# A change to a kernel

A Trainium2 kernel in Tile. Each change is traced through the code before it is run; then its result is given, and at the end why.

## The inputs

From the reference program:

~~~python
kernel_name = 'mk_gnn_resnorm_d1_gnn_r8_608c05'
~~~

The reference program's inputs, by name, type and shape:

~~~text
x: float32 [6250, 256]
src: int32 [200000]
dst: int32 [200000]
L0_gnn_W_gc: float32 [256, 256]
L0_gnn_b_gc: float32 [256]
L0_gnn_W_res: float32 [256, 256]
L0_gnn_b_res: float32 [256]
L0_gnn_Wg: float32 [256, 64]
L0_gnn_bg: float32 [64]
L0_gnn_w1: float32 [64, 256, 512]
L0_gnn_b1: float32 [64, 512]
L0_gnn_w2: float32 [64, 512, 256]
L0_gnn_b2: float32 [64, 256]
L0_gnn_gamma: float32 [256]
L0_gnn_beta: float32 [256]
~~~

## The kernel

This version passes the check below. Parts that the changes do not touch are left out, as marked.

~~~python
from contextlib import ExitStack
import concourse.bass as bass
import concourse.tile as tile
from concourse import mybir
from concourse.bass import ds
from concourse.masks import make_identity
from concourse._compat import with_exitstack
F32 = mybir.dt.float32
F32R = mybir.dt.float32r
BF16 = mybir.dt.bfloat16
FP16 = mybir.dt.float16
I32 = mybir.dt.int32
# ... lines 13 to 16 left out
PSUM = bass.MemoryType.PSUM
# ... lines 18 to 22 left out
N = 6250
TP = 125
NT = N // TP
D = 256
H = 512
E = 64
# ... lines 29 to 31 left out
NE = 200000
NGR = 1568
NGU = -(-NE // 128)
WIN = 128
# ... lines 36 to 57 left out
SYNCED = mybir.DependencyInfo(mybir.DependencyClass.Sync, mybir.DependencyReason.DATA)
def _node(g):
    return N * min(1.0, g * 128 / NE) ** 2
def _plan():
# ... lines 62 to 72 left out
    while 16.0 + 1.03 * (pe + (NGU - g) * 0.265) < (NGU - g) * 1.6:
        best = None
        for w in range(2, 11):
            for k in range(1, 12):
                n = 1
                while fits(g, k, w, n + 1):
# ... lines 79 to 84 left out
                if best is None or c / (n * k) < best[0]:
                    best = (c / (n * k), k, w, n)
        _, k, w, n = best
        dense.append((g, k, w, n))
# ... lines 89 to 91 left out
    while g < NGU:
        k = 1
        while g + k < NGU and span(g, k + 1) <= WIN:
            k += 1
        gather.append((g, k))
        g += k
    return dense, gather, pe
DENSE, GATHER, DENSE_PE = _plan()
GD = GATHER[0][0]
ND = len(DENSE)
WMAX = max(c[2] for c in DENSE)
NPM = -(-max(c[3] for c in DENSE) // 8) * 8
NC = ND + len(GATHER)
LG = -(-GD // 32) * 32
LANES = 36
APART = [c[1] * 128 * (N * max(_node(c[0]), 0.5)) ** 0.5 >= NE for c in DENSE]
# ... lines 108 to 112 left out
def gnn_moe_kernel(ctx, tc, x_in, src, dst, bases, nexts, firsts, parts, lasts, W_gc, b_gc, W_res, b_res, Wg, bg, w1, b1, w2, b2,
                   gamma, beta, out):
    nc = tc.nc
    V, S, G, T = nc.vector, nc.scalar, nc.gpsimd, nc.tensor
    def floor_div(o, v, by):
        V.tensor_scalar(o, v, 1.0 / by, 0.5 / by - 0.5, op0=ALU.mult, op1=ALU.add)
        V.tensor_scalar(o, o, MAGIC, MAGIC, op0=ALU.add, op1=ALU.subtract)
    def node_rows(ap, t0, n):
        return ap[t0 * TP:(t0 + n) * TP, :].rearrange("(t p) d -> p t d", p=TP)
    def node_dma(eng, to_sbuf, tile_ap, rows):
        for a, b in ((0, 112), (112, TP)):
            if to_sbuf:
                eng.dma_start(out=tile_ap[a:b], in_=rows[a:b])
            else:
                eng.dma_start(out=rows[a:b], in_=tile_ap[a:b])
    def bcast_rows(ap, n):
        return ap.rearrange("(o d) -> o d", o=1).to_broadcast([n, ap.shape[0]])
    def f32(ap):
        return ap.bitcast(F32)
    dram = ctx.enter_context(tc.tile_pool(name="dram", bufs=1, space=DRAM))
# ... lines 133 to 135 left out
    x_dram = dram.tile([N, D], F32, name="x_dram")
    mis_dram = dram.tile([128, NGR], F32, name="mis_dram")
    y_dram = dram.tile([2 * N + 128 * COLS, D], F32, name="y_dram")
    const = ctx.enter_context(tc.tile_pool(name="const", bufs=1))
# ... lines 140 to 145 left out
    for a in range(0, NT * WMAX, 128):
        b = min(a + 128, NT * WMAX)
        V.tensor_scalar(iota_h[:, a:b, :], iota_f[:, :b - a, None].to_broadcast([128, b - a, 2]), float(a), None,
                        op0=ALU.add)
    iota_2 = const.tile([128, 128, 2], BF16, name="iota_2")
    V.tensor_copy(iota_2, iota_f[:, :, None].to_broadcast([128, 128, 2]))
# ... lines 152 to 154 left out
    top = const.tile([TP, NT, 2], F32, name="top")
    topi = const.tile([TP, NT, 2], U32, name="topi")
    bsum = const.tile([TP, D], F32, name="bsum")
    wgate = const.tile([128, 2, E], F32, name="wgate")
    bgate = const.tile([TP, E], F32, name="bgate")
    with tc.tile_pool(name="edges", bufs=1) as ep, ExitStack() as later:
# ... lines 161 to 166 left out
        places = ep.tile([ND, NPM], I32, name="places")
# ... lines 168 to 174 left out
        for c, (g0, k, w, n) in enumerate(DENSE):
            a = g0
            while a < g0 + k * n:
# ... lines 178 to 180 left out
                cuts.append((a, b, w))
                a = b
        def pairs(t, c0, n, m):
            return t[:, c0:c0 + n].rearrange("p (c r) -> p c r", r=2)[:, :, None, :] \
                .to_broadcast([128, n // 2, m, 2])
        def hot_pairs(o, t, c0, n, m):
            V.tensor_tensor(o, pairs(t, c0, n, m),
                            iota_2[:, None, :m, :].to_broadcast([128, n // 2, m, 2]), ALU.is_equal)
# ... lines 189 to 194 left out
        with tc.tile_pool(name="late", bufs=1) as lp, tc.tile_pool(name="both", bufs=2) as bp, \
                tc.tile_pool(name="deg", bufs=1) as dp, tc.tile_pool(name="hot", bufs=2) as hp, \
# ... lines 197 to 215 left out
            G.dma_start(out=first, in_=firsts.to_broadcast([128, NC]))
            base = dp.tile([128, GD], F32, name="base")
            G.dma_start(out=base, in_=bases.to_broadcast([128, GD]))
            V.memset(key[:, GD - 1:], 0.0)
            part = dp.tile([128, 2, ND], F32, name="part")
            G.dma_start(out=part, in_=parts.rearrange("p (k c) -> p k c", k=2))
            G.dma_start(out=okc, in_=lasts.to_broadcast([128, ND]))
            G.dma_start(out=following[:, :GD], in_=nexts.to_broadcast([128, GD]))
            state = {}
            def load(t):
                if t < NT and t % 2 == 0:
                    state[t] = ld.tile([TP, 2, D], F32, name="f", bufs=3)
                    node_dma(nc.sync, True, state[t], node_rows(x_in, t, 2))
# ... lines 229 to 238 left out
            for c, (g0, k, w, n) in enumerate(DENSE):
                if c == ND - 1 or DENSE[c + 1][2] != w:
                    G.memset(wide[:, DENSE[a][0]:g0 + k * n], float(w - 1))
                    wides.append((DENSE[a][0], g0 + k * n, w))
                    S.activation(rows_w[:, 0, a:c + 1], ones[:, a:c + 1], AF.Copy, scale=float(w - 1))
                    a = c + 1
            for a, c in ((0, APART.index(True)), (APART.index(True), ND)):
                assert all(APART[c:]) or not any(APART[a:c])
                S.activation(rows_w[:, 2, a:c], ones[:, a:c], AF.Copy, scale=float(APART[a]))
            S.activation(rows_w[:, 1, :], rows_w[:, 0, :], AF.Copy, scale=-1.0, bias=float(WIN - 1))
# ... lines 249 to 257 left out
            for k, values in enumerate((LOW, HIGH)):
                c = 0
                while c < NC:
                    m = 1
                    while c + m < NC and values[c + m] == values[c]:
# ... lines 263 to 290 left out
            run = dp.tile([128, NC], F32, name="run")
            neg = dp.tile([128, NC], F32, name="neg")
            def windows():
                V.tensor_scalar(first, first, float(N), None, op0=ALU.min)
                V.tensor_tensor_scan(run, ones[:, :NC], first, 0.0, op0=ALU.mult, op1=ALU.max)
                V.tensor_copy(base_i, run[0:1, :])
                G.tensor_scalar(neg, run, -1.0, None, op0=ALU.mult)
                G.memset(shift, 0.0)
                G.tensor_tensor(shift[:, 1:ND], run[:, :ND - 1], run[:, 1:ND], ALU.subtract)
                G.tensor_tensor(shift[:, ND:NC], run[:, ND:NC], run[:, ND - 1:NC - 1], ALU.subtract)
                G.tensor_scalar(shift, shift, pidx, None, op0=ALU.add)
                V.tensor_tensor(pos, part[:, 0, :], first[:, :ND], ALU.subtract)
                G.tensor_tensor(okc, okc, first[:, :ND], ALU.subtract)
                G.tensor_tensor(okc, okc, rows_w[:, 0, :], ALU.add)
                G.tensor_tensor(part[:, 1, :], part[:, 1, :], part[:, 0, :], ALU.subtract)
            def off_parts():
                V.tensor_tensor(away[:, 0, :], part[:, 1, :], rows_w[:, 0, :], ALU.is_gt)
                V.tensor_tensor(away[:, 1, :], part[:, 1, :], rows_w[:, 2, :], ALU.is_lt)
                V.tensor_add(away[:, 0, :], away[:, 0, :], away[:, 1, :])
            def off_windows():
                V.tensor_scalar(away[:, 1, :], okc, float(WIN - 1), None, op0=ALU.is_gt)
                V.tensor_tensor(away[:, 2, :], run[:, :ND], first[:, :ND], ALU.is_gt)
            def off_limits():
                V.tensor_tensor(limits[:, 0, :], limits[:, 0, :], run[0:1, :], ALU.is_gt)
                V.tensor_tensor(limits[:, 1, :], limits[:, 1, :], run[0:1, :], ALU.is_lt)
                V.tensor_reduce(off_place, limits.rearrange("p k c -> p (k c)"), AX.X, ALU.max)
            def placed():
# ... lines 318 to 322 left out
                V.tensor_copy(places, pp[:, :NPM])
            CG = 32
            degp = ps_deg.tile([128, 2 * NT], F32, name="degp")
            def turned(t):
# ... lines 327 to 331 left out
                S.copy(state["fT", t], pt)
            def project(t):
# ... lines 334 to 339 left out
                S.copy(hx[:, t % 2, :], pr)
                if t % 2:
                    node_dma(nc.sync, False, hx[:, :, D:], node_rows(r_dram, t - 1, 2))
                    node_dma(nc.sync, True, f32(hrow[:, t - 1:t + 1, D:2 * D]), hx[:, :, :D])
            dstf = lp.tile([128, NGR], F32, name="dstf", tag="dst")
            mf = lp.tile([128, NGR], F32, name="mf", tag="b")
            masks = {
# ... lines 347 to 349 left out
                22: lambda: S.activation(kd, unfit, AF.Copy, accum_out=nmis[:, 0:1]),
                23: lambda: S.activation(mf[:, :GD], unfit, AF.Copy, scale=-4.0 * FAR, bias=4.0 * FAR),
                26: lambda: V.tensor_scalar(past, keyg, 0.0, None, op0=ALU.is_ge),
                29: lambda: V.scalar_tensor_tensor(fit, keyg, float(WIN), past, op0=ALU.is_lt, op1=ALU.mult),
                30: lambda: S.activation(past, fit, AF.Copy, accum_out=nmis[:, 1:2]),
                31: lambda: S.activation(mf[:, GD:], fit, AF.Copy, scale=FAR),
                33: lambda: G.dma_start(out=mis_dram, in_=mf),
            }
            off = [(S.activation, (keyg[:, g0 - GD:g0 - GD + k], dstf[:, g0:g0 + k], AF.Identity),
                    neg[:, ND + c:ND + c + 1]) for c, (g0, k) in enumerate(GATHER)]
            YR = 2 * N // 128
            def zero_rows(r, n):
                nc.sync.dma_start(out=y_dram[0:128 * YR, :].rearrange("(p r) d -> p r d", p=128)[:, r:r + n, :],
                                  in_=zeros[:, None, :D].to_broadcast([128, n, D]))
            turned(0)
            for i in range(NGR // CG):
# ... lines 366 to 370 left out
                if i == 2:
# ... lines 372 to 374 left out
                    for g, h, w in wides:
                        S.activation(wide[:, g:h], hi_b[:, g:h], AF.Copy, scale=0.5 * w)
                    G.dma_start(out=dstf, in_=dst)
                    windows()
                if i == 3:
                    nc.sync.dma_start(out=bsum, in_=bcast_rows(b_gc, TP))
                    nc.sync.dma_start(out=bres, in_=bcast_rows(b_res, TP))
                    nc.sync.dma_start(out=wgate, in_=Wg.rearrange("(k p) d -> p k d", p=128))
                    nc.sync.dma_start(out=bgate, in_=bcast_rows(bg, TP))
                if i == 8:
                    G.tensor_tensor(bsum, bsum, bres, ALU.add)
# ... lines 386 to 405 left out
                if i % 6 == 0 and 6 <= i <= 42:
                    r = i // 6 * 7
                    nc.scalar.dma_start(out=z_dram[0:6272, :].rearrange("(p r) d -> p r d", p=128)[:, r - 7:r, :],
                                        in_=zeros[:, None, :].to_broadcast([128, 7, D + 2]))
# ... lines 410 to 412 left out
                if i == 7:
                    S.activation(keyg[:, NGU - GD:], dstf[:, NGU:], AF.Copy)
                if i == NGR // CG - 1:
                    S.activation(kd[:, :1], ones[:, :1], AF.Sqrt)
# ... lines 417 to 423 left out
            S.activation(s_out, s_out, AF.Sqrt)
# ... lines 425 to 427 left out
            V.reciprocal(s_out, s_out)
# ... lines 429 to 437 left out
            T.transpose(pdm, dmax.to_broadcast([TP, 128]), ident[:TP, :TP])
# ... lines 439 to 444 left out
        with tc.tile_pool(name="xs", bufs=1) as xs, tc.tile_pool(name="hotg", bufs=2) as hg, \
                tc.tile_pool(name="res", bufs=1) as rsp, tc.tile_pool(name="rows", bufs=1) as rp, \
                tc.tile_pool(name="hotc", bufs=2) as hc, tc.tile_pool(name="cnt", bufs=1) as cp, \
                tc.tile_pool(name="ps_c", bufs=4, space=PSUM) as ps_c, \
                tc.tile_pool(name="ps_s", bufs=1, space=PSUM) as ps_s, \
                tc.tile_pool(name="ps_g", bufs=2, space=PSUM) as ps_g:
            counts = [cp.tile([128, NT, WIN], F32R, name=f"counts{i}") for i in range(2)]
            for i, t0, clear in [(0, t0, c) for t0, c in zip(range(0, NT - 10, 10), (V, G, V, G))] + \
                    [(1, t0, G) for t0 in range(0, NT, 10)]:
                clear.memset(f32(counts[i][:, t0:t0 + 10, :]), 0.0)
            NR = 8
            ring = []
            for i in range(NR):
                r = rp.tile([128, 2 * D + 2], F32R, name=f"r{i}")
                G.memset(f32(r[:, 2 * D:2 * D + 1]), 1.0)
                G.memset(f32(r[:, 2 * D + 1:]), 0.0)
                ring.append(r)
            def fetch(r, idx):
                G.indirect_dma_start(out=f32(r[:, :2 * D]), out_offset=None, in_=h_dram[:, :],
                                     in_offset=bass.IndirectOffsetOnAxis(ap=idx, axis=0))
            def add_rows(pg, r, hot, first, last):
                T.matmul(pg, hot, r[:, D:], start=first, stop=False)
                T.matmul(pg[:, :D], hot, r[:, :D], start=False, stop=last)
            def rows_of(col, name):
                to = rsp.tile([WIN, WIN], F32, name=name)
                V.tensor_scalar(to, iota_f, shift[:, col:col + 1], None, op0=ALU.is_equal)
                return to
            def sums_done(res, c):
                row = nc.values_load(base_i[0:1, c:c + 1], engines=(SP_E,), min_val=0, max_val=N,
# ... lines 474 to 480 stand in the diff
                    S.activation(hrow[:, u, :D], f32(hrow[:, u, D:2 * D]), AF.Copy, scale=s_out[:, u:u + 1])
                for u in (t - 1, t):
                    V.scalar_tensor_tensor(hrow[:, u, D:2 * D], f32(hrow[:, u, D:2 * D]), s_out[:, u:u + 1],
                                           f32(hrow[:, u, :D]), op0=ALU.mult, op1=ALU.subtract)
                if t % 5 == 4 or t % 10 == 5:
                    n = 6 if t % 10 == 5 else 4
                    node_dma(nc.sync, False, f32(hrow[:, t + 1 - n:t + 1, :2 * D]), node_rows(h_dram, t + 1 - n, n))
            def left_edges():
                V.tensor_sub(nmis[:, 0:1], nmis[:, 0:1], nmis[:, 1:2])
                V.tensor_add(nmis[:, 0:1], nmis[:, 0:1], held_by)
                V.tensor_sub(nmis[:, 0:1], nmis[:, 0:1], okd)
                pn = banks[1][0:1, :128]
                T.transpose(pn, nmis[:, 0:1], ident)
                spare = xs.tile([TP, 2], F32, name="s_in")
                nm, again = spare[0:1, 0:1], spare[0:1, 1:2]
                V.tensor_reduce(nm, pn, AX.X, ALU.max)
                V.tensor_scalar(again, nm, 1.0, off_place, op0=ALU.add, op1=ALU.max)
                V.tensor_scalar(again, again, 1.0, None, op0=ALU.min)
                V.tensor_copy(redo, again)
                V.tensor_scalar(nm, nm, 1.0, float(NGU), op0=ALU.add, op1=ALU.mult)
                V.tensor_scalar(nm, nm, float(NGU), None, op0=ALU.min)
                V.tensor_copy(some, nm)
            groups = [(c, j, i) for c, (g0, k, w, n) in enumerate(DENSE) for j in range(n) for i in range(k)]
            KB = 2
            hots, los = {}, {}
            def lo_of(q):
                if q * PAIRS < GD:
                    live["between"] = True
                    los[q] = hc.tile([128, PAIRS // 2, 128, 2], BF16, name="lo")
                    hot_pairs(los[q], lo_b, q * PAIRS, PAIRS, 128)
            def hot_of(q):
                if q >= len(cuts):
                    return
                live["between"] = True
                a, b, w = cuts[q]
                e, m = a - a % 2, NT * w
                n = b + b % 2 - e
                hot = hc.tile([128, n * m], BF16, name="hotk", bufs=KB, padded_shape=[128, NT * LANES])
                hot = hot.rearrange("p (c j r) -> p c j r", j=m, r=2)
                V.tensor_tensor(hot, pairs(key, e, n, m), iota_h[:, None, :m, :].to_broadcast([128, n // 2, m, 2]),
                                ALU.is_equal)
                for g in range(a, b):
                    hots[g] = hot[:, (g - e) // 2, :, (g - e) % 2]
            def count(g):
                c, j, i = groups[g]
                g0, k, w, n = DENSE[c]
                if i == 0:
                    live["pc"] = ps_c.tile([128, 512], F32, name="pc")
                r = g % PAIRS
                pc = live["pc"][:, :NT * w]
                T.matmul(pc, los[g // PAIRS][:, r // 2, :, r % 2], hots.pop(g), start=(i == 0),
                         stop=(i == k - 1))
                if g % PAIRS == 1:
                    lo_of(g // PAIRS + 1)
                if g == cuts[cut_of[g]][1] - 1:
                    hot_of(cut_of[g] + KB)
                if i == k - 1:
                    if j % 8 == 0:
# ... lines 539 to 560 stand in the diff
                    live["between"] = False
            def multiply(c, t):
                sm, by = banks[c % 2][:, :D + 2], counts[c % 2][:TP, t, :]
                T.matmul(sm, by, hrow[:, t, D:], start=(t == 0), stop=False)
                T.matmul(sm[:, :D], by, hrow[:, t, :D], start=False, stop=(t == NT - 1))
                if c and t == 9:
                    live["over"] = rows_of(c, "overd")
                if c and t == 25:
                    T.matmul(sm, live["over"], ends_met["dense"], start=False, stop=False)
                if t == NT - 1:
                    res = rsp.tile([WIN, D + 2], F32, name="resd")
                    S.activation(res, sm, AF.Copy, scale=okc[:, c:c + 1])
                    ends_met["dense"] = res
                    if c < ND - 1:
                        sums_done(res, c)
            def last_rows():
                pw, res = banks[(ND - 1) % 2][:, :D + 2], ends_met["dense"]
                T.matmul(pw, rows_of(ND, "overd"), ends_met["gather"], start=True, stop=True)
                V.tensor_tensor(res, pw, res, ALU.add)
                sums_done(res, ND - 1)
            made = {"below": 0, "above": NT, "gathered": len(GATHER)}
            def x_load(rows_z, rows_r, n):
                z = xs.tile([TP, 2, D + 2], F32, name="z")
                xr = xs.tile([TP, 2, D], F32, name="xr2")
                node_dma(nc.sync, True, z[:, :n, :], rows_z)
# ... lines 586 to 600 stand in the diff
                        T.transpose(bank[:, (2 * u + k) * TP:(2 * u + k + 1) * TP], xr[:, u, k * 128:(k + 1) * 128],
                                    ident[:TP, :TP])
                xT = xs.tile([128, 4 * TP], F32, name="xT", bufs=1)
                S.copy(xT[:, :2 * n * TP], bank[:, :2 * n * TP])
                return xT
            def x_logits(bank, xT, n):
                for u in range(n):
                    for k in range(2):
                        T.matmul(bank[:TP, u * E:(u + 1) * E], xT[:, (2 * u + k) * TP:(2 * u + k + 1) * TP],
# ... lines 610 to 624 stand in the diff
                    t0 = made["below"]
                    made["below"] += 2
                elif made["above"] - above >= 2:
                    made["above"] -= 2
                    t0 = made["above"]
                else:
                    return
                live["x"] = (t0, *x_load(node_rows(z_dram, t0, 2), node_rows(r_dram, t0, 2), 2))
            def x_step(c, t):
                bank = banks[(c + 1) % 2]
                twice = c >= ND - 2
# ... lines 636 to 653 stand in the diff
                    return n * (0.18 + k * (0.09 + 0.035 * w)) + 4.0
                lo_of(0)
                made_of = 1
                for q in range(KB):
                    hot_of(q)
                    halves(made_of)
                    made_of += 2
                S.activation(counts[0][:, NT - 10:, :], iota_f[:, None, :].to_broadcast([128, 10, WIN]), AF.Copy, scale=0.0)
                g, n = 0, DENSE[0][1] * DENSE[0][3]
                for g in range(n):
                    yield of_one_hots(0) / n, lambda g=g: count(g)
                    if g % 4 == 3:
                        yield 1.0, lambda t=made_of: halves(t)
                        made_of += 2
                for c in range(ND):
                    todo, us = {}, 0.0
                    if c < ND - 1:
                        g0, k, w, n = DENSE[c + 1]
                        us = max(0.021 + 0.0208 * w, (of_one_hots(c + 1) - 12.6) / (n * k),
                                 (n * (0.2 + w * 0.03) + 5.0 - 12.6) / (n * k))
                        for j in range(n):
                            todo.setdefault(1 + j * 42 // n, []).extend(range(g0 + j * k, g0 + j * k + k))
                    for t in range(NT):
                        for g in todo.get(t, []):
                            yield us, lambda g=g: count(g)
                        if c == 0 and t % 2 == 0 and made_of < NT:
                            yield 1.0, lambda t=made_of: halves(t)
# ... lines 681 to 693 left out
            def hot_rows(n):
                if n >= len(rows):
                    return
                live["between"] = True
# ... lines 698 to 700 left out
                V.tensor_tensor(hot[:, :m, :], keyg[:, g - GD:g - GD + m, None].to_broadcast([128, m, WIN]),
                                iota_f[:, None, :].to_broadcast([128, m, WIN]), ALU.is_equal)
                for u in range(m):
                    batch[n + u] = (hot[:, u, :], n + m if u == 0 else None)
            def gather(n):
                i, g = rows[n]
                g0, k = GATHER[i]
                if g == g0:
                    live["pg"] = ps_g.tile([WIN, D + 2], F32, name="pg")
                hot, further = batch.pop(n)
                if further is not None:
                    hot_rows(further)
                top = i == len(GATHER) - 1
                add_rows(live["pg"], ring[n % NR], hot, g == g0, top and g == g0 + k - 1)
                if n + NR < len(rows):
                    fetch(ring[n % NR], srcg[:, rows[n + NR][1] - GD:rows[n + NR][1] - GD + 1])
                if g == g0 and not top:
                    live["overg"] = rows_of(ND + i + 1, "overg")
                if g == g0 + k - 1:
                    if not top:
                        T.matmul(live["pg"], live["overg"], ends_met["gather"], start=False, stop=True)
                    res = rsp.tile([WIN, D + 2], F32, name="resg")
                    S.copy(res, live["pg"])
# ... lines 724 to 731 left out
            for us, run in work:
                run()
                now += us
                while n < len(rows) and now > LEAD + n * every:
# ... lines 736 to 743 left out
            ge = later.enter_context(tc.tile_pool(name="gen", bufs=1))
# ... lines 745 to 747 left out
            with tc.For_i(0, n_groups, 1) as gi:
                ends = ge.tile([128, 2], F32, name="ends")
                nc.sync.dma_start(out=ends[:, 0:1], in_=mis_dram[:, ds(gi, 1)])
                G.dma_start(out=ends[:, 1:2], in_=dst[:, ds(gi, 1)])
# ... lines 752 to 762 left out
                nc.sync.dma_start(out=sidx, in_=src[:, ds(gi, 1)])
                pe = ps_c.tile([128, 2, 128], F32, name="pe", tag="pc", padded_shape=[128, 2, 256])
                for k in range(2):
                    T.transpose(pe[:, k, :], ends[:, k:k + 1].to_broadcast([128, 128]), ident)
                low = ge.tile([128, 2], F32, name="low")
                V.tensor_reduce(low[:, 0:1], pe[:, 0, :], AX.X, ALU.min)
                V.tensor_reduce(low[:, 1:2], pe[:, 1, :], AX.X, ALU.max)
                num = ge.tile([128, 1], F32, name="num")
                V.tensor_sub(num, low[:, 1:2], low[:, 0:1])
                V.tensor_scalar(num, num, float(WIN), 0.0, op0=ALU.add, op1=ALU.max)
                floor_div(num, num, WIN)
                numi = ge.tile([1, 1], I32, name="numi")
                V.tensor_copy(numi, num[0:1, :])
                start = ge.tile([128, 1], F32, name="start")
                V.tensor_copy(start, low[:, 0:1])
                n_win = nc.values_load(numi, min_val=0, max_val=N // WIN + 1,
                                       skip_runtime_bounds_check_because="counted from the node numbers")
                with tc.For_i(0, n_win, 1):
                    at = ge.tile([128, 1], F32, name="at")
                    V.tensor_sub(at, ends[:, 0:1], start)
                    zi = ge.tile([128, 1], I32, name="zi")
                    V.tensor_scalar(zi, pidx, start, None, op0=ALU.add)
                    pg = ps_g.tile([WIN, D + 2], F32, name="pg")
                    fetch(ring[0], sidx)
                    hot = hg.tile([128, WIN], F32R, name="hot_e", tag="hot", padded_shape=[128, HB * WIN])
                    V.tensor_scalar(hot, iota_f, at, None, op0=ALU.is_equal)
                    add_rows(pg, ring[0], hot, True, True)
                    res = rsp.tile([WIN, D + 2], F32, name="res_e", tag="resg")
                    S.copy(res, pg)
                    add_to_nodes(res, zi)
                    V.tensor_scalar(start, start, float(WIN), None, op0=ALU.add)
            with tc.For_i(0, NT, 1) as ti:
# ... lines 795 to 805 stand in the diff
            left_over = (made["below"], made["above"])
    ones = ctx.enter_context(tc.tile_pool(name="onepool", bufs=1)).tile([128, 128], F32, name="ones")
    V.memset(ones, 1.0)
    b1T = ctx.enter_context(tc.tile_pool(name="b1pool", bufs=1)).tile([128, 4, E], F32, name="b1T")
    xpool = ctx.enter_context(tc.tile_pool(name="xpool", bufs=1))
    x = xpool.tile([TP, NT, D], F32, name="x")
    rpool = ctx.enter_context(tc.tile_pool(name="route", bufs=1))
    ids = rpool.tile([128, COLS], I32, name="ids")
    dest = rpool.tile([128, COLS], I32, name="dest")
    gates = rpool.tile([TP, 2, NT], F32, name="gates")
    c0 = rpool.tile([TP, D], F32, name="c0")
    order = rpool.tile([1, E], I32, name="order")
    nleft = rpool.tile([1, 1], I32, name="nleft")
    tile_b = rpool.tile([TP, NT], BF16, name="tile_b")
    digit = rpool.tile([TP, 2], F32, name="digit")
    past = rpool.tile([TP, 2, NT], F32, name="past")
    blk = rpool.tile([TP, 2, NT], F32, name="blk")
    inb = rpool.tile([TP, 2, NT], BF16, name="inb")
    valid = rpool.tile([TP, 2, NT], F32, name="valid")
    first_of = rpool.tile([TP, E], F32, name="first_of")
    dump8 = rpool.tile([128, FULL], F32, name="dump8")
    rtp = tc.tile_pool(name="rt", bufs=1)
    rt = rtp.__enter__()
    ones_b = rt.tile([128, 128], BF16, name="ones_b")
    G.memset(ones_b, 1.0)
    upto_b = rt.tile([128, 128], BF16, name="upto_b")
# ... lines 832 to 837 left out
    for g, n in zip(going, (NA, NB)):
        S.activation(g, iota_f[:TP, None, :n].to_broadcast([TP, E, n]), AF.Copy, scale=0.0, bias=1.0)
        S.activation(g[:, :, 0:1], iota_f[:TP, :E, None], AF.Copy, scale=0.0)
# ... lines 841 to 856 left out
    G.tensor_copy(number, pidx[:E].to_broadcast([E, 128]))
# ... lines 858 to 863 left out
    with tc.tile_pool(name="xw", bufs=1) as xw, tc.tile_pool(name="xl", bufs=3) as xl, \
            tc.tile_pool(name="xt", bufs=4) as xt, \
# ... lines 866 to 871 left out
        both = [rt.tile([TP, E, n], BF16, name=f"both{k}") for k, n in enumerate((NA, NB))]
        incl = [rt.tile([TP, E, n], BF16, name=f"incl{k}") for k, n in enumerate((NA, NB))]
        def picked(a, b, o):
            V.tensor_copy(ex[:, :, o:o + b - a], topi[:, a:b, 0:2].rearrange("p t j -> p j t"))
        def chosen(k):
# ... lines 877 to 879 left out
            for j in range(2):
                V.tensor_tensor(pick[k][j].rearrange("p e (c r) -> p e c r", r=2),
                                exb[:, j, o:o + n].rearrange("p (c r) -> p c r", r=2)[:, None, :, :].to_broadcast(shape),
                                iota_2[:TP, :E, None, :].to_broadcast(shape), ALU.is_equal)
# ... lines 884 to 887 left out
        def turn(t):
# ... lines 889 to 891 left out
            turned[t] = xt.tile([128, 2, TP], F32, name="xT")
            S.copy(turned[t], pt)
# ... lines 894 to 900 left out
        with tc.manual_schedule():
            sums = {}
            for t0 in range(ta, tb, 2):
                n = min(2, tb - t0)
                z = xl.tile([TP, 2, D + 2], F32, name="z")
                node_dma(nc.sync, True, z[:, :n, :], node_rows(z_dram, t0, n))
                node_dma(nc.sync, True, x[:, t0:t0 + n, :], node_rows(r_dram, t0, n))
# ... lines 908 to 912 left out
            for t0, z in sums.items():
                n = min(2, tb - t0)
                V.tensor_tensor(x[:, t0:t0 + n, :], x[:, t0:t0 + n, :], bsum[:, None, :].to_broadcast([TP, n, D]),
                                ALU.add)
                s_in = xl.tile([TP, 2], F32, name="s_in")
                V.tensor_scalar_max(s_in[:, :n], z[:, :n, D], 1.0)
                S.activation(s_in[:, :n], s_in[:, :n], AF.Sqrt)
                V.reciprocal(s_in[:, :n], s_in[:, :n])
                for t in range(t0, t0 + n):
                    V.scalar_tensor_tensor(x[:, t, :], z[:, t - t0, :D], s_in[:, t - t0:t - t0 + 1], x[:, t, :],
# ... lines 923 to 929 left out
            logit = xt.tile([TP, tb - ta, E], F32, name="logit")
            V.tensor_tensor(logit, turned["pl"], bgate[:, None, :].to_broadcast([TP, tb - ta, E]), ALU.add)
            best = xt.tile([TP, tb - ta, 8], F32, name="best")
            besti = xt.tile([TP, tb - ta, 8], U32, name="besti")
            for t in range(ta, tb):
                V.max(out=best[:, t - ta, :], in_=logit[:, t - ta, :])
                V.max_index(out=besti[:, t - ta, :], in_max=best[:, t - ta, :], in_values=logit[:, t - ta, :])
            V.tensor_copy(top[:, ta:tb, :], best[:, :, :2])
            V.tensor_copy(topi[:, ta:tb, :], besti[:, :, :2])
            for t in range(ta, tb):
                T.matmul(p0, ones[:TP, :TP], x[:, t, :], start=(t == ta), stop=(t == tb - 1))
            S.activation(c0, p0, AF.Copy, scale=1.0 / ((tb - ta) * TP))
            node_dma(nc.sync, False, x[:, ta:tb, :], node_rows(x_dram, ta, tb - ta))
            for a, b in ((0, ta), (tb, NT)):
                for t0 in range(a, b, 10):
                    n = min(10, b - t0)
                    node_dma(nc.sync, True, x[:, t0:t0 + n, :], node_rows(x_dram, t0, n))
        for k in range(4):
            pb = ps_x.tile([128, E], F32, name="pb", tag="pl")
            T.transpose(pb, b1row[:, k * 128:(k + 1) * 128], ident[:E, :E])
            S.copy(b1T[:, k, :], pb)
# ... lines 951 to 956 left out
    def in_order(ins):
        if not as_written:
            tc.keep_in_program_order(ins)
    def first_weights(at):
        er = nc.values_load(at, engines=(SP_E, DVE_E), min_val=0, max_val=E - 1,
                            skip_runtime_bounds_check_because="an expert")
        w1s = wp.tile([128, 2, H], F32, name="w1s")
        in_order(nc.sync.dma_start(out=w1s, in_=w1v[ds(er, 1)].rearrange("o p k h -> (o p) k h")))
        b1c = gx.tile([128, 4], F32, name="b1c", bufs=4)
        V.tensor_copy(b1c, b1T[:, :, ds(er, 1)].rearrange("p c o -> p (c o)"))
        return w1s, b1c
    def second_weights(at):
        er = nc.values_load(at, engines=(SP_E,), min_val=0, max_val=E - 1,
# ... lines 970 to 972 left out
        in_order(nc.sync.dma_start(out=w2s, in_=w2v[ds(er, 1)].rearrange("o p k d -> (o p) k d")))
        in_order(nc.sync.dma_start(out=b2s, in_=b2[ds(er, 1), :].to_broadcast([128, D])))
# ... lines 975 to 979 left out
    V.tensor_sub(g2, top[:, :, 1], top[:, :, 0])
    S.activation(g2, g2, AF.Exp)
    g1 = rt.tile([TP, NT], F32, name="g1")
    V.tensor_scalar(g1, g2, 1.0, None, op0=ALU.add)
    V.reciprocal(g1, g1)
# ... lines 985 to 988 left out
    with tc.tile_pool(name="ps_r", bufs=1, space=PSUM) as ps_r, tc.manual_schedule(engines={PE_E}):
# ... lines 990 to 992 left out
        def ranks(k, e0, n):
# ... lines 994 to 997 left out
            if k:
                T.matmul(rk, ones_b[:TP, :TP], incl[0][:, e0:e0 + n, NA - 1:].to_broadcast([TP, n, m]), start=False,
# ... lines 1000 to 1017 left out
        T.transpose(cps[:, 1, :], first_b.to_broadcast([E, 128]), ident[:E, :E])
# ... lines 1019 to 1025 left out
        for a in parts:
            rk, k, e0, n, m = early.pop(0) if early else ranks(*a)
            T.matmul(rk, step_b, place_b[:, e0:e0 + n, None].to_broadcast([1, n, m]), start=False, stop=True)
# ... lines 1029 to 1031 left out
        while n > 2:
# ... lines 1033 to 1043 left out
    for k, r in enumerate(turns[:3]):
        firsts_of.append(first_weights(order[0:1, r:r + 1]))
        if k < 2:
            seconds_of.append(second_weights(order[0:1, r:r + 1]))
# ... lines 1048 to 1054 left out
        V.scalar_tensor_tensor(lack, past, float(c), lack if k else blk, op0=ALU.is_ge, op1=ALU.add)
    col = rt.tile([TP, 2, NT], F32, name="col")
    V.scalar_tensor_tensor(col, past, 1.0, blk, op0=ALU.add, op1=ALU.add)
    V.scalar_tensor_tensor(col, lack, float(MOST), col, op0=ALU.is_lt, op1=ALU.mult)
    blk_b = rt.tile([TP, 2, NT], BF16, name="blk_b")
    V.tensor_scalar(blk_b, col, -1.0, None, op0=ALU.add)
    V.tensor_scalar(valid, rank, float(CAP), None, op0=ALU.is_lt)
    TB = 10
    def table(pool, id_t, id_p, blk_b, n):
        for t0 in range(0, NT, TB):
            for j in range(2):
                shape = [TP, TB // 2, 128, 2]
                q = pool.tile(shape, BF16, name="q")
                V.tensor_tensor(q, inb[:, j, t0:t0 + TB].rearrange("p (c r) -> p c r", r=2)[:, :, None, :]
                                .to_broadcast(shape), iota_2[:TP, None, :, :].to_broadcast(shape), ALU.is_equal)
                q_p = pool.tile(shape, BF16, name="q_p")
                S.activation(q_p, q, AF.Copy, scale=digit[:, j:j + 1])
                q_t = pool.tile(shape, BF16, name="q_t")
                V.tensor_tensor(q_t, q, tile_b[:, t0:t0 + TB].rearrange("p (c r) -> p c r", r=2)[:, :, None, :]
                                .to_broadcast(shape), ALU.mult)
                shape = [TP, TB // 2, n, 2]
                cols = pool.tile(shape, BF16, name="cols")
                V.tensor_tensor(cols, blk_b[:, j, t0:t0 + TB].rearrange("p (c r) -> p c r", r=2)[:, :, None, :]
                                .to_broadcast(shape), iota_2[:TP, None, :n, :].to_broadcast(shape), ALU.is_equal)
# ... lines 1079 to 1083 left out
    def tokens(pool, id_t, id_p, dump, n, ids, dest):
        idp = pool.tile([128, n], F32, name="idp")
        S.copy(idp, id_p)
# ... lines 1087 to 1091 left out
        V.scalar_tensor_tensor(idp, idf, 0.0, dump, op0=ALU.is_equal, op1=ALU.mult)
# ... lines 1093 to 1112 left out
    with tc.tile_pool(name="ex", bufs=2) as xp, \
# ... lines 1114 to 1117 left out
        def free_of_last(w):
            written.append(w)
            n = len(written)
            last = n == COLS
            if n > AHEAD and not last:
                for u in written[-AHEAD:-1]:
                    tc.declare_no_dep(w, u, reason="different rows of y_dram")
                tc.add_manual_dep(w, written[-AHEAD - 1].name, SYNCED, reason="the fourth write before")
            if last:
                for u in written[-AHEAD - 1:-1]:
                    tc.add_manual_dep(w, u.name, SYNCED, reason="all writes before")
# ... lines 1129 to 1133 left out
        def rows_in(idc, m, static=True):
            xgs = []
            for k, at in enumerate(idc):
                n = min(128, m - k * 128)
                xg = gx.tile([128, D], F32, name="xg")
                kept(static)(out=xg[:n], out_offset=None, in_=x_dram[:, :],
                             in_offset=bass.IndirectOffsetOnAxis(ap=at[:n], axis=0))
                xgs.append(xg)
# ... lines 1142 to 1151 left out
        def first_layer(w1s, b1_e, xgT, m):
            hT = xp.tile([128, 4, FIRST], F32, name="hT")
            def piece(c):
# ... lines 1155 to 1158 left out
                S.activation(hT[:, c, :m], ph[:, :m], AF.Gelu, bias=b1_e[:, c:c + 1])
            return hT, [lambda c=c: piece(c) for c in range(4)]
        def second_layer(w2s, b2s, hT, to, m, static):
            def block(k):
                n = min(128, m - k * 128)
                py = ps_y.tile([128, D], F32, name="py")
# ... lines 1165 to 1169 left out
                w = kept(k == 0 and static)(out=y_dram[:, :],
                                         out_offset=bass.IndirectOffsetOnAxis(ap=to[k][:n], axis=0),
                                         in_=ys[:n], in_offset=None)
                if static:
                    free_of_last(w.ins)
            return [lambda k=k: block(k) for k in range(len(to))]
        def expert(at, idc, to, m):
            w1s, b1_e = first_weights(at)
            w2s, b2s = second_weights(at)
            hT, pieces = first_layer(w1s, b1_e, turned_in(rows_in(idc, m, False), m), m)
            for run in pieces + second_layer(w2s, b2s, hT, to, m, False):
                run()
        def columns(tab, e):
# ... lines 1183 to 1185 left out
        def slotted():
            rows = [rows_in(columns(ids, e), slots_of_turn[e]) for e in range(EARLY)]
            xgTs = [turned_in(rows[0], slots_of_turn[0])]
            hTs = []
            for e in range(-1, E):
                if e >= 0:
                    ahead(e)
                if 0 <= e < E - EARLY:
                    rows.append(rows_in(columns(ids, e + EARLY), slots_of_turn[e + EARLY]))
                first, second = [], []
                if e + 1 < E:
                    hT, first = first_layer(*firsts_of[e + 1], xgTs[e + 1], slots_of_turn[e + 1])
                    hTs.append(hT)
                if e >= 0:
                    second = second_layer(*seconds_of[e], hTs[e], columns(dest, e), slots_of_turn[e], True)
                for run in first[:2]:
                    run()
                if e + 2 < E:
                    xgTs.append(turned_in(rows[e + 2], slots_of_turn[e + 2]))
                if e % 4 == 0 and e < NT:
                    xs = x[:, e:min(e + 4, NT), :]
                    V.tensor_tensor(xs, xs, c0[:, None, :].to_broadcast([TP, min(4, NT - e), D]), ALU.subtract)
                for k in range(4):
                    for run in second[k:k + 1] + first[2 + k:3 + k]:
                        run()
                if e % 4 == 1 and e > 4 and e // 4 * 4 - 4 < NT:
                    t0 = e // 4 * 4 - 4
                    n = min(4, NT - t0)
                    G.tensor_tensor(fb[:, t0:t0 + n, :], fb[:, t0:t0 + n, :],
                                    bet[:, None, :].to_broadcast([TP, n, D]), ALU.add)
        def ahead(e):
            if e % 4 == 2:
                t0 = e // 4 * 4
                n = min(4, NT - t0)
                if n > 0:
                    for a, b in ((0, 112), (112, TP)):
                        nc.sync.dma_start(out=fb[a:b, t0:t0 + n, :], in_=node_rows(x_in, t0, n)[a:b])
            if e + 2 < E:
                seconds_of.append(second_weights(order[0:1, turns[e + 2]:turns[e + 2] + 1]))
            if e + 3 < E:
                firsts_of.append(first_weights(order[0:1, turns[e + 3]:turns[e + 3] + 1]))
        with tc.manual_schedule(engines={PE_E, ACT_E, DVE_E, SP_E}):
            as_written.append(True)
# ... lines 1229 to 1232 left out
        with tc.For_i(0, n_left, 1), tc.tile_pool(name="all", bufs=1) as ap:
            with tc.For_i(0, E, 1) as r:
                mine = ap.tile([TP, 2, NT], F32, name="mine")
                V.tensor_scalar(mine, past, first_of[:, ds(r, 1)], None, op0=ALU.is_equal)
# ... lines 1237 to 1246 left out
                with tc.For_i(0, FULL, 1) as i:
                    idc = xp.tile([128, 1], I32, name="idc")
                    V.tensor_copy(idc, ids8[:, ds(i, 1)])
                    to = xp.tile([128, 1], I32, name="toc")
                    V.tensor_copy(to, dest8[:, ds(i, 1)])
                    expert(order[0:1, ds(r, 1)], [idc], [to], 128)
    y_rows = y_dram[0:2 * N, :].rearrange("(n j) d -> n (j d)", j=2)
    with tc.tile_pool(name="fin", bufs=1) as fp, tc.tile_pool(name="gat", bufs=8) as gp, \
# ... lines 1255 to 1258 left out
        S.activation(eps[:, 1:2], eps[:, 0:1], AF.Sqrt)
        pm = ps_m.tile([TP, D], F32, name="pm")
        pv = ps_m.tile([TP, D], F32, name="pv")
        for t0 in range(0, NT, 2):
            yr = gp.tile([TP, 2, 2, D], F32, name="yr")
            node_dma(nc.sync, True, yr.rearrange("p t j d -> p t (j d)"), node_rows(y_rows, t0, 2))
# ... lines 1265 to 1269 left out
            S.activation(sq, x[:, t0:t0 + 2, :], AF.Square)
# ... lines 1271 to 1280 left out
        V.tensor_scalar(scale, scale, 0.0, BN_EPS, op0=ALU.max, op1=ALU.add)
        S.activation(scale, scale, AF.Sqrt)
        V.reciprocal(scale, scale)
# ... lines 1284 to 1286 left out
        part = {}
        groups, t0 = [], 0
        for n in [1, 2, 3] + [5] * ((NT - 10) // 5) + [3, 1]:
            groups.append((t0, n))
            t0 += n
        assert t0 == NT
        def scaled(t0, n):
            xs, fs = x[:, t0:t0 + n, :], fb[:, t0:t0 + n, :]
            V.tensor_tensor(xs, xs, scale[:, None, :].to_broadcast([TP, n, D]), ALU.mult)
            V.tensor_tensor(fs, fs, less[:, None, :].to_broadcast([TP, n, D]), ALU.subtract)
        def sums(t0, n):
# ... lines 1298 to 1302 left out
            part[t0] = lm
        def squares(t0, n):
            ssq = fl.tile([TP, 5], F32, name="ssq", bufs=3)
            for t in range(n):
                sq = fl.tile([TP, D], F32, name="sq2")
                S.activation(sq, x[:, t0 + t, :], AF.Square, bias=part[t0][:, t:t + 1],
                             accum_out=ssq[:, t:t + 1])
            S.activation(ssq[:, :n], ssq[:, :n], AF.Sqrt, scale=1.0 / D, bias=eps[:, 0:1])
            part["ssq", t0] = ssq
        def rows_out(t0, n):
            rs, lm = part.pop(("ssq", t0)), part.pop(t0)
            V.reciprocal(rs[:, :n], rs[:, :n])
            V.tensor_mul(lm[:, :n], lm[:, :n], rs[:, :n])
            o = fl.tile([TP, 5, D], F32, name="o")
            for t in range(n):
                S.activation(o[:, t, :], x[:, t0 + t, :], AF.Identity, scale=rs[:, t:t + 1], bias=lm[:, t:t + 1])
            node_dma(nc.sync, False, o[:, :n, :], node_rows(out, t0, n))
        for i, g in enumerate(groups):
            scaled(*g)
# ... lines 1322 to 1328 left out
def kernel(**inputs):
# ... lines 1330 to 1336 left out
    def put(name, a):
        arrays[f"in_{name}_dram"] = a
        args.append(nc.dram_tensor(f"in_{name}_dram", a.shape, _mybir.dt.from_np(a.dtype), kind="ExternalInput").ap())
    for name in _INS:
# ... lines 1341 to 1345 left out
        put(name, a)
        if name == "dst":
# ... lines 1348 to 1353 left out
            put("bases", b)
            put("nexts", s)
            put("firsts", _np.ascontiguousarray(a[0:1, [c[0] for c in DENSE + GATHER]]))
# ... lines 1357 to 1362 left out
            put("parts", b)
            put("lasts", _np.ascontiguousarray(a[0:1, [c[0] + (c[3] - 1) * c[1] for c in DENSE]]))
# ... lines 1365 to 1369 left out
~~~

## The check

Each version is built for the chip and then run in the instruction-level simulator with its race detector on. The run must end, and the outputs must be finite and agree with the reference within bounds. A version can fail by a data race, a semaphore race, a deadlock, NaN or inf, wrong values, a read of memory that it has not written, or a refusal by the build. The simulator fills memory that was never written with NaN and refuses most reads of bytes that still belong to an earlier tile. Tile gives a tile its slot at its first write; tiles of one tag take their slots in the order in which the code first writes them, while other ready work may be reordered; a deadlock over slots is found when the kernel is built.

## Change 1, to the kernel above

~~~diff
--- before.py
+++ after.py
@@ -474,7 +474,7 @@
                                      skip_runtime_bounds_check_because="at most N")
                 nc.sync.dma_start(out=z_dram[ds(row, WIN), :], in_=res)
             ends_met = {}
-            live = {"between": False}
+            live = {"between": False, "carry": []}
             banks = [ps_s.tile([128, 512], F32, name=f"sm{i}") for i in range(2)]
             def halves(t):
                 for u in (t - 1, t):
@@ -539,22 +539,27 @@
                         _, live["at"] = nc.values_load_multi_w_load_instructions(
                             places[c:c + 1, j:j + 8], engines=(ACT_E, DVE_E), min_val=0, max_val=WIN - w,
                             skip_runtime_bounds_check_because="clipped to what the window leaves")
-                    carried()
+                    carried(1)
                     at, pc = live["at"][j % 8], pc.rearrange("p (t w) -> p t w", w=w)
                     if j == 0:
-                        live["adds"] = []
-                        S.copy(counts[c % 2][:, :, :w], pc)
+                        live["adds"], live["carry"] = [], []
+                        live["puts"] = [S.copy(counts[c % 2][:, :, :w], pc).ins]
                     else:
                         put = S.copy(counts[c % 2][:, :, 1:][:, :, ds(at, w - 1)], pc[:, :, 1:])
                         for a in live["adds"]:
                             tc.declare_no_dep(put.ins, a, reason="other columns of the window")
-                        live["carry"] = (counts[c % 2][:, :, ds(at, 1)], pc[:, :, 0:1], APART[c])
+                        live["carry"].append((counts[c % 2][:, :, ds(at, 1)], pc[:, :, 0:1], APART[c]))
+                        live["puts"].append(put.ins)
                     if j == n - 1:
-                        carried()
-            def carried():
-                if "carry" in live:
-                    to, more, apart = live.pop("carry")
+                        carried(0)
+            def carried(but):
+                while len(live["carry"]) > but:
+                    to, more, apart = live["carry"].pop(0)
                     add = V.tensor_tensor(to, more, f32(to), ALU.add).ins
+                    j = len(live["adds"])
+                    tc.add_manual_dep(add, live["puts"][j].name, SYNCED, reason="the column of the part in front")
+                    for a in live["puts"][j + 1:]:
+                        tc.declare_no_dep(add, a, reason="columns behind it")
                     for a in live["adds"][:None if live["between"] else -1] if apart else ():
                         tc.declare_no_dep(add, a, reason="another column of the window")
                     live["adds"].append(add)
@@ -586,15 +591,19 @@
                 node_dma(nc.sync, True, xr[:, :n, :], rows_r)
                 return z, xr
             def x_make(z, xr, n, rows_x):
-                V.tensor_tensor(xr[:, :n, :], xr[:, :n, :], bsum[:, None, :].to_broadcast([TP, n, D]), ALU.add)
                 s_in = xs.tile([TP, 2], F32, name="s_in")
-                V.tensor_scalar_max(s_in[:, :n], z[:, :n, D], 1.0)
-                S.activation(s_in[:, :n], s_in[:, :n], AF.Sqrt)
-                V.reciprocal(s_in[:, :n], s_in[:, :n])
-                for u in range(n):
+                def roots():
+                    V.tensor_scalar_max(s_in[:, :n], z[:, :n, D], 1.0)
+                    S.activation(s_in[:, :n], s_in[:, :n], AF.Sqrt)
+                def biased():
+                    V.tensor_tensor(xr[:, :n, :], xr[:, :n, :], bsum[:, None, :].to_broadcast([TP, n, D]), ALU.add)
+                    V.reciprocal(s_in[:, :n], s_in[:, :n])
+                def scaled(u):
                     V.scalar_tensor_tensor(xr[:, u, :], z[:, u, :D], s_in[:, u:u + 1], xr[:, u, :],
                                            op0=ALU.mult, op1=ALU.add)
-                node_dma(nc.sync, False, xr[:, :n, :], rows_x)
+                    if u == n - 1:
+                        node_dma(nc.sync, False, xr[:, :n, :], rows_x)
+                return [roots, biased] + [lambda u=u: scaled(u) for u in range(n)]
             def x_turn(bank, xr, n):
                 for u in range(n):
                     for k in range(2):
@@ -610,15 +619,21 @@
                                  wgate[:, k, :], start=(k == 0), stop=(k == 1))
             def x_top(bank, n, to, toi):
                 logit = xs.tile([TP, 2, E], F32, name="logit", bufs=1)
-                V.tensor_tensor(logit[:, :n, :], bank[:TP, :n * E].rearrange("p (t e) -> p t e", t=n),
-                                bgate[:, None, :].to_broadcast([TP, n, E]), ALU.add)
                 best = xs.tile([TP, 2, 8], F32, name="best")
                 besti = xs.tile([TP, 2, 8], U32, name="besti")
-                for u in range(n):
-                    V.max(out=best[:, u, :], in_=logit[:, u, :])
-                    V.max_index(out=besti[:, u, :], in_max=best[:, u, :], in_values=logit[:, u, :])
-                V.tensor_copy(to, best[:, :n, :2])
-                V.tensor_copy(toi, besti[:, :n, :2])
+                def biased():
+                    V.tensor_tensor(logit[:, :n, :], bank[:TP, :n * E].rearrange("p (t e) -> p t e", t=n),
+                                    bgate[:, None, :].to_broadcast([TP, n, E]), ALU.add)
+                def largest():
+                    for u in range(n):
+                        V.max(out=best[:, u, :], in_=logit[:, u, :])
+                def places():
+                    for u in range(n):
+                        V.max_index(out=besti[:, u, :], in_max=best[:, u, :], in_values=logit[:, u, :])
+                def copied():
+                    V.tensor_copy(to, best[:, :n, :2])
+                    V.tensor_copy(toi, besti[:, :n, :2])
+                return [biased, largest, places, copied]
             def x_next(c):
                 below, above = BELOW[c], ABOVE[made["gathered"]] if made["gathered"] < len(GATHER) else NT
                 if below - made["below"] >= 2:
@@ -636,18 +651,22 @@
                 u = (t - 10) % 18 if twice else t - 10
                 if u == 0 and "x" in live:
                     t0, z, xr = live["x"]
-                    x_make(z, xr, 2, node_rows(x_dram, t0, 2))
+                    live["steps"] = x_make(z, xr, 2, node_rows(x_dram, t0, 2))
+                if u in (0, 2, 4, 6) and live.get("steps"):
+                    live["steps"].pop(0)()
                 if u == 10:
                     now = live.pop("x", None)
                     if now:
                         live["xT"] = (now[0], x_turn(bank, now[2], 2))
                     if c and (c, t) != (ND - 1, 38):
                         x_next(c)
-                if u == (14 if twice else 22) and "xT" in live:
+                if u == (13 if twice else 22) and "xT" in live:
                     x_logits(bank, live["xT"][1], 2)
-                if u == (17 if twice else 27) and "xT" in live:
+                if u == (14 if twice else 26) and "xT" in live:
                     t0 = live.pop("xT")[0]
-                    x_top(bank, 2, top[:, t0:t0 + 2, :], topi[:, t0:t0 + 2, :])
+                    live["steps"] = x_top(bank, 2, top[:, t0:t0 + 2, :], topi[:, t0:t0 + 2, :])
+                if u in ((14, 15, 16, 17) if twice else (26, 28, 30, 32)) and live.get("steps"):
+                    live["steps"].pop(0)()
             def dense():
                 def of_one_hots(c):
                     g0, k, w, n = DENSE[c]
@@ -795,11 +814,13 @@
                 def rows_at(ap):
                     return ap[0:N, :].rearrange("(t p) d -> t p d", p=TP)[ds(ti, 1)].rearrange("t p d -> p t d")
                 z, xr = x_load(rows_at(z_dram), rows_at(r_dram), 1)
-                x_make(z, xr, 1, rows_at(x_dram))
+                for run in x_make(z, xr, 1, rows_at(x_dram)):
+                    run()
                 x_logits(banks[1], x_turn(banks[0], xr, 1), 1)
                 most = ge.tile([TP, 1, 2], F32, name="most")
                 mosti = ge.tile([TP, 1, 2], U32, name="mosti")
-                x_top(banks[1], 1, most, mosti)
+                for run in x_top(banks[1], 1, most, mosti):
+                    run()
                 V.tensor_copy(top[:, ds(ti, 1), :], most)
                 V.tensor_copy(topi[:, ds(ti, 1), :], mosti)
             later.close()
~~~

### Trace

1. Hunks in order.
- `live` gains `"carry": []`; no buffer.
- `count`/`carried`: the carry add into `counts[c % 2][:, :, ds(at, 1)]` from PSUM `pc` (pool `ps_c`, bufs 4) is issued one part later; a list `puts`, a manual SYNCED edge and new `declare_no_dep` pairs between add and puts.
- `x_make` becomes closures `roots`, `biased`, `scaled(u)`; tile `s_in` (pool `xs`, bufs 1, tag `s_in`) is written at u=0 and read up to u=6.
- `x_top` becomes closures `biased`, `largest`, `places`, `copied`; tiles `logit`, `best`, `besti`; reads `bank`.
- `x_step`: steps at u = 0,2,4,6; logits at 13/22; top steps at 14..17 or 26,28,30,32.
- The `For_i(0, NT)` fallback runs the closures back to back.

2. Order of issue in `count`, parts numbered p. A_p is the add for part p, P_p its put.
- p=0: `carried(1)` finds an empty list, since the previous chunk ended with `carried(0)`. puts=[P0].
- p=1: list empty; P1; carry=[1]; puts=[P0,P1].
- p=2: length 1, no add. P2; `adds` is empty; carry=[1,2].
- p=3: A1 is issued with `j = len(live["adds"])` = 0: edge on P0, no_dep on P1, P2. Then P3, no_dep on A1.
- Middle p: A_{p-2} with j=p-3: edge on P_{p-3}, no_dep on P_{p-2}, P_{p-1}.
- p=n-1: A_{n-3}, P_{n-1}, then `carried(0)`: A_{n-2} (edge P_{n-3}; no_dep P_{n-2}, P_{n-1}) and A_{n-1} (edge P_{n-2}; no_dep P_{n-1}).
So A_p always waits on P_{p-1} and is free of P_p, P_{p+1} and all later puts. The index j is the right one.

3. Do the freed pairs share SBUF bytes? A_p touches column at_p; P_q writes columns at_q+1 .. at_q+w-1. The passing code declares every put free of every earlier add, which already needs at_q+1 > at_p for q>p, so places do not decrease in the checked data. P_p starts at at_p+1, and P_{p+1} at at_{p+1}+1 > at_p. The SBUF columns are disjoint.

4. Is the column's earlier writer still ordered before the add? Column at_p may be covered by P_{p-1}, which has the manual edge, or by earlier puts, for which no `declare_no_dep` is issued and which the tracker keeps or ScalarE's FIFO puts ahead of P_{p-1}. Does a later put now overwrite a column before a delayed add? P_{p+1} does not contain at_p by step 3. Values are unchanged. Add-to-add edges: the loop `live["adds"][:None if live["between"] else -1] if apart` is as before; in `carried(0)` the second add sees `between` False (line 561) and keeps its edge on the add before it.

5. Do the freed pairs share a PSUM bank? P_p is `S.copy(..., pc[:, :, 1:])`, a ScalarE read of pc_p. A_p is `V.tensor_tensor(to, more, ...)` with `more = pc[:, :, 0:1]`, a VectorE read of the same pc_p, one bank (`[128, 512]` fp32), all 128 partitions. The Trainium skill, "PSUM — Partial Sum Buffer", states that two engines on one bank and quadrant collide, read against read included and on disjoint columns too. In the passing code A_p kept its edge on P_p: the no_dep loop covered only put-after-add and add-after-add. Now `for a in live["puts"][j + 1:]` starts at index j+1 = p, which is P_p itself, and declares the add independent of it. The reason string speaks only of `counts` columns, but the call names an instruction pair, so the same-bank serialisation of A_p after P_p falls with it.

6. Does another line order A_p after P_p?
- A1: its edges are P0, the matmuls of pc_1, the `at` load and the earlier clears of `counts[0]`. P1 is an ACT instruction after P0; waiting on P0's completion says nothing of P1.
- A2 waits on P1 and, at most, on A1; P2 is not among them.
- Last trips: P_{n-1} and A_{n-1} are issued almost together; A_{n-1} waits on P_{n-2}, A_{n-2} and the matmuls of pc_{n-1}, and P_{n-1} waits on those matmuls too. Both can start at the same moment on the one bank.
- VectorE neighbours: `hot_of`/`lo_of` wait for PE to release `hotk`/`lo` slots; those matmuls wait for a `pc` slot four parts back, so they carry P_{p-3} or thereabouts, not P_p. An x step could carry a later ACT tick now and then, not for every part, and in chunk 0's first pass there are only `halves` steps.
No printed line orders the two reads of pc_p.

7. PSUM slots of tag `pc`. pc_p is released after A_p, issued at the end of part p+2. Live at that point: pc_p, pc_{p+1}, pc_{p+2}: three of 4 slots; pc_{p+4} needs the slot of pc_p, long after A_p is issued. No cycle. The registers `live["at"]` are reloaded at j%8==0 while one or two carries from the earlier load are pending; the passing code had one pending across the reload, each load gives fresh values, so the need rises slightly at most.

8. `x_make` steps. With n=2 the list has 4 entries, popped at u=0,2,4,6, all before `x_turn` and `x_next` at u=10. In twice mode u=(t-10)%18: t=0..9 gives 8..17, t=10..27 and 28..45 full rounds, t=46..49 gives 0..3. At t=46, u=0: an x loaded at t=38 gets `roots` and, at t=48, `biased`; `scaled` at u=4 and 6 would need t=50 and 52.

9. Following step 8. For c=ND-1, `(c, t) != (ND - 1, 38)` skips the load. For c=ND-2, `x_next` at t=38 is allowed. If it loads a pair and `x_step` runs at t=46 and 48, the two `scaled` steps stay in the list; chunk ND-1 starts at u=8, at t=2 (u=10) `x_turn` transposes an xr without the z term, and `x_top` at u=14 replaces `live["steps"]`. The x rows of that pair would never be stored to `x_dram`. Whether this happens depends on the caller of `x_step` (lines 681 to 693) and on `BELOW`/`ABOVE`, which are left out. The fallback loop, if it runs, would rewrite everything. This stays open, and it arises late in the run.

10. `x_top` steps. Non-twice: logits at t=32, steps at t=36,38,40,42, all below 50; `bank` is read only in `biased`, before the next chunk's matmul with `start=(t == 0)`. Twice: logits u=13, steps u=14..17, finished before the next u=0. `biased` has one PSUM input. `best`, `besti`, `logit` are written in order before their reads. The tag `s_in` is shared with `spare` in `left_edges`, whose call site is left out. The fallback loop only swaps `roots` and the bias add, which touch different tiles.

11. Weighing. The fault of steps 5 and 6 is met first: chunk 0's counts, from A1 against P1 onward and most plainly at the last part, give unordered ScalarE and VectorE accesses to one PSUM bank. It rests on `declare_no_dep` lifting the bank edge for the pair. The dropped steps of step 9 come later and hang on unseen lines; they would show as NaN or wrong values. The forecast is a data race in the form of a PSUM bank conflict.

Verdict before the run: it fails with a data race (chance of passing: 27 in 100).

### Result

The version failed with a data race.

~~~text
PsumBankConflict: PSUM bank conflict (core 0): DVE READ(pc_3139) and the earlier Activation READ(pc_3139) both use PSUM bank 2, partitions 0-31, and nothing orders them: the earlier instruction is Activation instruction #214 and engine DVE is only synchronized with Activation instructions through #213.
Prior Instruction I-3143 : ACT TensorCopy wait:S[Activation_49]>=200 out=[dt.float32r@counts0_2888_set:R[Activation_tmp_30193][[6400, 128], [128, 50]]] in=[dt.float32@pc_3139_set+1:[[512, 128], [2, 50]]]  update:S[Activation_49]++1
Current Instruction I-3151 : DVE TensorTensor wait:S[DVE_49]>=210 out=[dt.float32r@counts0_2888_set:R[DVE_tmp_30215][[6400, 128], [128, 50]]] in=[dt.float32@pc_3139_set:[[512, 128], [2, 50]], dt.float32@counts0_2888_set:R[DVE_tmp_30215][[6400, 128], [128, 50]]] op=AluOpType.add  update:S[DVE_49]++1
~~~

## Trying a fix

Steps 5 and 6 found this fault. Activation #214 (I-3143) is the put of pc_3139, DVE I-3151 is that part's add, and #213, through which DVE is synchronized, fits `puts[j]`. The repair must keep the edge on `puts[j + 1]`, the put that reads the add's own bank.

~~~diff
--- before.py
+++ after.py
@@ -559,5 +559,5 @@
                     j = len(live["adds"])
                     tc.add_manual_dep(add, live["puts"][j].name, SYNCED, reason="the column of the part in front")
-                    for a in live["puts"][j + 1:]:
+                    for a in live["puts"][j + 2:]:
                         tc.declare_no_dep(add, a, reason="columns behind it")
                     for a in live["adds"][:None if live["between"] else -1] if apart else ():
~~~

With `j = p - 1`, the slice now begins at the put of part p + 1, whose `pc` is another live tile, so each add keeps its bank edge on its own put, the last part included. The delay by one part stays. No wait points forward, so no cycle arises. The remaining risk is a second fault that the first hid: chiefly steps of `x_make` cut off at t = 46, which depends on left-out calls and likely does not occur. Chance of passing: 84 in 100.

The patched version passed the check.

The pass confirms that keeping the put of the add's own part ordered closes the conflict; the patched version was not run on a chip. The patch cures the fault and gives up only the overlap of those two reads, which the bank forbids. The add still comes a part later, and the manual edge stays. That #213 is `puts[j]` is possible but not shown by the message: a ScalarE instruction of another step, such as `halves`, may stand between two puts.

## Why change 1 failed

The rule comes from the Trainium skill, "PSUM — Partial Sum Buffer": a ScalarE and a VectorE access to one bank and quadrant at the same time collide, two reads on disjoint columns included. On a chip, a collision of two reads ends the run with status 1004, and the reads mostly return wrong data. The kernel before the change freed puts from earlier adds, never an add from an earlier put, so Tile's own bank edge protected the pair.

The trace in hindsight. Step 5 decided it, and step 2's indices, on which it rests, hold. The result settles step 11's doubt: `declare_no_dep` does lift the bank edge. Step 6 is too wide where it says that no printed line orders the two reads. In `halves`, VectorE reads what ScalarE has just written in `hrow`, so a `halves` issued between a put and its add can order that pair. It does not do so for every part, and the last add of a chunk is issued right after its own put. Step 9 left its question open, since it rests on left-out lines (the caller of `x_step`, `BELOW`, `ABOVE`); the patched version keeps that schedule and passes, so it did no harm in this check. Step 7's remark on registers was a guess. Which part failed is not named; it is not "A1 against P1", since a `halves` is issued between those two.

To carry over. When a change adds `declare_no_dep` over a slice of instructions, run the index by hand and compare every operand of each freed pair, not only the one in the reason string; a ScalarE and a VectorE instruction that access one PSUM bank and quadrant, whether they read or write, must stay ordered, directly or through other waits.
